# A change to a kernel

A Trainium2 kernel in raw Bass. Each change is traced through the code before it is run; then its result is given, and at the end why.

## The inputs

The reference program's inputs, by name, type and shape:

~~~text
x: float32 [4, 1024, 256]
ctx_2048: float32 [4, 77, 512]
mask_BxS2_ik0: int32 [4, 77]
L0_attn_Wq: float32 [256, 256]
L0_attn_bq: float32 [256]
L0_attn_Wk: float32 [256, 256]
L0_attn_bk: float32 [256]
L0_attn_Wv: float32 [256, 256]
L0_attn_bv: float32 [256]
L0_attn_Wo: float32 [256, 256]
L0_attn_bo: float32 [256]
L0_attn_ln_g: float32 [256]
L0_attn_ln_b: float32 [256]
L0_xattn_b: float32 [1]
L0_ffn_router_w: float32 [256, 8]
L0_ffn_up_w: float32 [8, 256, 1024]
L0_ffn_down_w: float32 [8, 1024, 256]
~~~

## The kernel

This version passes the check below. Parts that the changes do not touch are left out, as marked.

~~~python
import math
from contextlib import ExitStack
import concourse.bass as bass
from concourse import mybir
F32 = mybir.dt.float32
F16 = mybir.dt.float16
BF16 = mybir.dt.bfloat16
I32 = mybir.dt.int32
ALU = mybir.AluOpType
ACT = mybir.ActivationFunctionType
AX_X = mybir.AxisListType.X
SUM = bass.bass_isa.ReduceOp.add
P = 128
B, N, C = 4, 1024, 256
CC = C // P
TB = N // P
NT = B * TB
LH, LD = 16, 16
HPC = P // LD
XH, XD = 8, 32
XPC = P // XD
KEYS = 77
# ... lines 23 to 25 left out
SLOTS = 256
# ... lines 27 to 30 left out
UBANKS = 4
# ... lines 32 to 41 left out
MASKED = -1e30
# ... lines 43 to 53 left out
HT = TB // HALVES
KG = 4
# ... lines 56 to 82 left out
def bank_uses():
    tr, sm, big = {}, {}, {}
    def use(table, *key):
        table[key] = len(table)
# ... lines 87 to 92 left out
    for s in range(STEPS):
        a, after = first_tile(s), first_tile(s + 1)
        c0, c1, c2, c3, c4 = (chain_tile(s, d) for d in range(5))
# ... lines 96 to 101 left out
        if c0 is not None:
            use(tr, "q", c0)
        if a is not None:
            use(big, "qkv", a)
# ... lines 106 to 113 left out
        if c0 is not None:
            use(sm, "out", c0)
# ... lines 116 to 120 left out
        if closing(s) is not None:
            use(sm, "kb", closing(s))
# ... lines 123 to 128 left out
            use(sm, "rt", c4)
        if closing(s) is not None:
            for c in range(CC):
                use(sm, "st", closing(s), c)
        for half in range(HALVES):
            b, i = divmod(s - HALF_STEPS[half], TB + 1)
            if i == 1 and 0 <= b < B:
                use(sm, "pos", b, half)
# ... lines 137 to 142 stand in the diff
    slots = nc.dram_tensor("slot_records", [EXP * CAP, REC], I32, kind="Internal").ap()
    with ExitStack() as all_:
        def keep(name, shape, dt):
            return all_.enter_context(nc.sbuf_tensor(name, shape, dt))
        k = {
            "wu": keep("w_up", [P, EXP, 2, CC, HID], F16),
            "wd": keep("w_down", [P, EXP, 2, HC, C], F16),
            "wpow": keep("w_pow", [P, 2 * EXP], F32),
# ... lines 151 to 161 left out
def attention(nc, k, rows, acc, slots, x, ctx, mask, Wq, bq, Wk, bk, Wv, bv, Wo, bo, ln_g, ln_b, xb, router, up, down):
    st = ExitStack()
    with st:
        def sb(name, shape, dt=F32):
            return st.enter_context(nc.sbuf_tensor(name, shape, dt))
        def ps(name, shape, dt=F32):
            return st.enter_context(nc.psum_tensor(name, shape, dt))
        def sem(name):
            return st.enter_context(nc.semaphore(name))
        ident, ones, nhalf, counted = k["ident"], k["ones"], k["nhalf"], k["counted"]
        QK = sb("QK", [P, TB, 2 * C])
        V = sb("V", [P, TB, CC, P + 1])
# ... lines 174 to 179 left out
        wqkv = sb("wqkv", [P, CC, 3 * C])
        woT = sb("woT", [P, CC, C])
        bias = sb("bias", [P, 3 * C])
        cvec = sb("cvec", [P, C])
        xT = sb("xinT", [P, CC, P])
# ... lines 185 to 190 left out
        bsel = sb("bsel", [P, HPC])
        state = sb("state", [P, CC, P + HPC])
# ... lines 193 to 198 left out
        pr = sb("pr", [P, XH, KEYS])
        pT = sb("pT", [P, FCH, P])
        rw = sb("rw", [P, CC, EXP])
        gb = sb("gb", [P, 2, CC])
        bcol = sb("bcol", [P, 1])
        kmx = sb("kmx", [P, C])
        kdiag = sb("kdiag", [P, CC, P])
        km2 = sb("km2", [P, CC])
# ... lines 207 to 212 stand in the diff
        rstd = sb("rstd", [P, 3, 4])
        xm = sb("xm", [P, 2, XH])
        xmb = sb("xmb", [P, 2, XH])
        xr8 = sb("xr8", [P, 2, XH])
        L = sb("L", [P, TB, EXP])
        lm = sb("lm", [P, TB])
        le = sb("le", [P, TB, EXP])
        cmpa = sb("cmpa", [P, HT, EXP, EXP], BF16)
# ... lines 221 to 225 left out
        before = sb("before", [P, P])
# ... lines 227 to 243 left out
        w_nat = QK[:, :, :].rearrange("p t c -> p (t c)")[:, 0:4 * CC * C].rearrange("p (w o c) -> p w o c", w=4, o=CC)
        slots_init = k["wu"][:, 0].rearrange("p s c h -> p (s c h)").bitcast(I32).rearrange("p (s w) -> p s w", w=REC)
        zeros = k["wu"][:, 1].rearrange("p s c h -> p (s c h)").bitcast(F32)[:, 0:C]
        spare = QK[:, :, :].rearrange("p t c -> p (t c)")
# ... lines 248 to 257 left out
        made, table_step = sem("made"), sem("table_step")
        setup_loaded, setup_loaded2 = sem("setup_loaded"), sem("setup_loaded2")
        consts, zeros_ready, zeros_stored = sem("consts"), sem("zeros_ready"), sem("zeros_stored")
        slots_made, slots_cleared = sem("slots_made"), sem("slots_cleared")
        xa_loaded = [sem(f"xa_loaded{i}") for i in range(2)]
        xres_loaded = [sem(f"xres_loaded{i}") for i in range(2)]
        acc_stored = [sem(f"acc_stored{i}") for i in range(3)]
        rows_stored = [sem(f"rows_stored{i}") for i in range(2)]
        scattered = [sem(f"scattered{h}") for h in range(HALVES)]
        ctx_loaded, mask_loaded, w_loaded, vx_loaded = sem("ctx_loaded"), sem("mask_loaded"), sem("w_loaded"), sem("vx_loaded")
        tr_ready, tr_copied = sem("tr_ready"), sem("tr_copied")
        sm_ready, sm_free = sem("sm_ready"), sem("sm_free")
# ... lines 270 to 277 stand in the diff
        mv_ready = [sem(f"mv_ready{i}") for i in range(3)]
        ve_ready = [sem(f"ve_ready{i}") for i in range(3)]
        rstd_ready = [sem(f"rstd_ready{i}") for i in range(3)]
        z_ready, x1_ready, x2_ready = sem("z_ready"), sem("x1_ready"), sem("x2_ready")
        xm_ready, xmb_ready, p_ready, xr8_ready, r2_ready = (
            sem("xm_ready"), sem("xmb_ready"), sem("p_ready"), sem("xr8_ready"), sem("r2_ready"))
        hi_ready, lo_ready = sem("hi_ready"), sem("lo_ready")
        route_step, le_shift, le_ready, counted_ready = sem("route_step"), sem("le_shift"), sem("le_ready"), sem("counted_ready")
        records_step, records_ready = sem("records_step"), sem("records_ready")
        wsq_ready, wstep, wsc_ready, whi_ready, w_split = (
            sem("wsq_ready"), sem("wstep"), sem("wsc_ready"), sem("whi_ready"), sem("w_split"))
# ... lines 289 to 293 left out
        def tr_bank(key):
            return trans[TR[key] % 2]
        def sm_bank(key):
            return small[SM[key] % 2]
        def big_bank(key):
            return big[BIG[key] % 2]
        def staging(n):
            if n < 2 * EXP - 1:
                return k["wd"][:, EXP - 1].rearrange("p s c h -> p (s c h)").bitcast(F32)
            return V[:, :, :, :].rearrange("p t c m -> p (t c m)")[:, 0:CC * HID]
        block = st.enter_context(nc.Block())
        @block.sync
        def _(sp):
# ... lines 307 to 310 left out
            for w, vec in enumerate((bq, bk, bv)):
                sp.dma_start(bias[:, w * C:(w + 1) * C], vec.partition_broadcast(P)).then_inc(setup_loaded2, 16)
# ... lines 313 to 320 left out
            def load_residual(g):
                if g >= 2:
                    sp.wait_ge(sm_free, SM["wo", g - 2] + 1)
                sp.dma_start(XRES[:, g % 2, :], x_in[g]).then_inc(xres_loaded[g % 2], 16)
            def load_context(b):
                if b >= 1:
                    sp.wait_ge(sm_ready, SM["kt", b - 1, CC - 1] + 1)
# ... lines 328 to 330 left out
            def load_values(b):
                if b == 0:
                    sp.wait_ge(consts, CONST_STEPS)
                else:
                    sp.wait_ge(sm_ready, SM["pv", TB * b - 1] + 1)
                for c, p, h, key, n in SEGMENTS:
                    sp.dma_start(vx[p:p + n, c, h - SPAN[c][0], 0:XD], ctx[b, key:key + n, C + h * XD:C + (h + 1) * XD]).then_inc(vx_loaded, 16)
# ... lines 338 to 347 left out
            def load_piece(n):
# ... lines 349 to 353 left out
                src = (up_in, down_in)[n % 2][n // 2]
                sp.dma_start(staging(n).rearrange("p (c h) -> p c h", c=src.shape[1]), src).then_inc(w_loaded, 16)
# ... lines 356 to 385 left out
        def _(pool):
            n = [0]
            def done(ins):
                n[0] += 1
                ins.then_inc(consts, 1)
# ... lines 391 to 395 left out
            done(pool.memset(V[:, :, :, P:P + 1], 1.0))
# ... lines 397 to 409 left out
            for tile, heads, d in ((hsel, XPC, XD), (bsel, HPC, LD)):
# ... lines 411 to 415 left out
            for c in range(CC):
                done(pool.tensor_copy(state[:, c, P:P + HPC], bsel[:, :]))
# ... lines 418 to 433 left out
            def inverse_deviation(kind, g):
                pool.wait_ge(mv_ready[kind], g + 1)
                at = g % 4
                pool.tensor_scalar(ve[:, kind, at:at + 1], mv[:, kind, at, 1:2], LN_EPS, None, ALU.add).then_inc(ve_ready[kind], 1)
                pool.wait_ge(ve_ready[kind], g + 1)
                pool.tensor_tensor(rstd[:, kind, at:at + 1], ve[:, kind, at:at + 1], nhalf[:, 0:1], ALU.pow).then_inc(rstd_ready[kind], 1)
            def residual_bias(g):
                pool.wait_ge(xres_loaded[g % 2], 16 * (g // 2 + 1))
                if g == 0:
                    pool.wait_ge(sm_free, SM["cv", CC - 1] + 1)
                pool.tensor_tensor(XRES[:, g % 2, :], XRES[:, g % 2, :], cvec[:, :], ALU.add).then_inc(xc_ready, 1)
            def second_residual(g):
                pool.wait_ge(x1_ready, g + 1)
                pool.wait_ge(sm_free, SM["pv", g] + 1)
                pool.tensor_tensor(X2[:, g % 3, :], X2[:, g % 3, :], X1[:, g % 3, :], ALU.add).then_inc(r2_ready, 1)
            def mask_row(b):
                pool.wait_ge(mask_loaded, 16 * (b + 1))
                pool.tensor_scalar(mrow[:, :], mint[:, :], -1.0, 1.0, ALU.mult, ALU.add).then_inc(mask_step, 1)
                pool.wait_ge(mask_step, b + 1)
                if b >= 1:
                    pool.wait_ge(big_ready, BIG["lg", TB * b - 1] + 1)
                for h in range(XPC):
                    ins = pool.tensor_scalar(mbf[:, h, :], mrow[:, :], MASKED, None, ALU.mult)
                ins.then_inc(mask_ready, 1)
# ... lines 458 to 462 left out
            for s in range(STEPS):
                c0, c1, c3, c4 = (chain_tile(s, d) for d in (0, 1, 3, 4))
# ... lines 465 to 467 left out
                if c0 is not None:
                    inverse_deviation(0, c0)
# ... lines 470 to 499 left out
        def _(act):
            for w in range(4):
                for o in range(CC):
                    act.wait_ge(tr_ready, TR["w", w, o] + 1)
                    dst = wqkv[:, :, w * C + o * P:w * C + (o + 1) * P] if w < 3 else woT[:, :, o * P:(o + 1) * P]
                    act.activation(dst, tr_bank(("w", w, o))[:, 0:CC, :], ACT.Copy).then_inc(tr_copied, 1)
            def copy_turned(dst, kind, g, scale=1.0):
                act.wait_ge(tr_ready, TR[kind, g] + 1)
                act.activation(dst[:, :, :], tr_bank((kind, g))[:, 0:CC, :], ACT.Copy, scale=scale).then_inc(tr_copied, 1)
            def copy_probs(kind, g):
                rows_, at, n = (P, 0, 4) if kind == "pa" else (FLAT - 4 * P, 4, 1)
                act.wait_ge(tr_ready, TR[kind, g] + 1)
                if g >= 1:
                    act.wait_ge(sm_ready, SM["pv", g - 1] + 1)
                act.activation(pT[0:rows_, at:at + n, :], tr_bank((kind, g))[0:rows_, 0:n, :], ACT.Copy).then_inc(tr_copied, 1)
# ... lines 515 to 520 left out
            def split_high(n):
                act.wait_ge(wsc_ready, n + 1)
                act.activation(high_place(n), staging(n), ACT.Copy, scale=wsc[:, 0:1]).then_inc(whi_ready, 1)
            def shares(b, half):
                act.wait_ge(le_shift, HALVES * b + half + 1)
                at = slice(HT * half, HT * (half + 1))
                act.activation(le[:, at, :], le[:, at, :], ACT.Exp).then_inc(le_ready, 1)
            copy_turned(xT, "x", 0)
            for s in range(STEPS):
                a, after = first_tile(s), first_tile(s + 1)
                c0, c1, c2, c3, c4 = (chain_tile(s, d) for d in range(5))
                if c1 is not None:
# ... lines 533 to 538 stand in the diff
                    copy_turned(xT, "x", after)
                for half in range(HALVES):
                    b, i = divmod(s - HALF_STEPS[half] - 1, TB + 1)
                    if i == 0 and 0 <= b < B:
                        shares(b, half)
                if a is not None:
                    act.wait_ge(qs_ready, a + 1)
                    act.activation(QK[:, a % TB, 0:C], QK[:, a % TB, 0:C], ACT.Exp).then_inc(qe_ready, 1)
                n, odd = divmod(s - FIRST_PIECE, 2)
                if odd == 1 and 0 <= n < 2 * EXP:
                    split_high(n)
                if c3 is not None:
                    copy_probs("pa", c3)
                    copy_probs("pb", c3)
# ... lines 553 to 562 stand in the diff
                    act.wait_ge(x2_ready, c4 + 1)
                    if c4 >= 2:
                        act.wait_ge(rows_stored[c4 % 2], 16 * (c4 // 2))
                    act.activation(XR[:, c4 % 2, 0:C], X2[:, c4 % 3, :], ACT.Copy, scale=XSCALE).then_inc(hi_ready, 1)
                    copy_turned(x2T, "x2", c4)
                if c2 is not None:
                    act.wait_ge(big_free, BIG["lg", c2] + 1)
                    act.activation(pr[:, :, :], pr[:, :, :], ACT.Exp).then_inc(p_ready, 1)
# ... lines 571 to 573 left out
        def _(dve):
            def small_wait(key):
                dve.wait_ge(sm_ready, SM[key] + 1)
                return sm_bank(key)
            dve.wait_ge(setup_loaded2, 16 * 8)
            dve.wait_ge(consts, ONES_MADE)
            for c in range(CC):
                dve.tensor_scalar(kdiag[:, c, :], ones[:, :], gb[:, 1, c:c + 1], None, ALU.mult).then_inc(lnbb_ready, 1)
            for c in range(CC):
                cv = small_wait(("cv", c))
                dve.tensor_tensor(cvec[:, c * P:(c + 1) * P], cv[:, 0:P], cvec[:, c * P:(c + 1) * P], ALU.add).then_inc(sm_free, 1)
            for c in range(CC):
                dve.tensor_scalar(woT[:, c, :], woT[:, c, :], gb[:, 0, c:c + 1], None, ALU.mult).then_inc(woT_ready, 1)
            def scale(n):
                at = k["wpow"][:, n:n + 1]
                norm2 = small_wait(("nm", n))
                dve.tensor_scalar(wcl[:, :], norm2[:, 0:1], 1e-30, None, ALU.max).then_inc(sm_free, 1)
                dve.wait_ge(sm_free, SM["nm", n] + 1)
                dve.tensor_scalar(wcl[:, :].bitcast(I32), wcl[:, :].bitcast(I32), 1, EXPONENT, ALU.logical_shift_right, ALU.bitwise_and).then_inc(wstep, 1)
                dve.wait_ge(wstep, 3 * n + 1)
                dve.tensor_scalar(at, wcl[:, :], ROOT_BIAS, None, ALU.mult).then_inc(wstep, 1)
# ... lines 595 to 597 left out
                dve.tensor_scalar(wsc[:, :], wrp[:, :], WTARGET, None, ALU.mult).then_inc(wsc_ready, 1)
            def split_low(n):
# ... lines 600 to 602 left out
                dve.scalar_tensor_tensor(out=at[:, 1, :], in0=staging(n), scalar=wsc[:, 0:1], in1=at[:, 0, :],
                                         op0=ALU.mult, op1=ALU.subtract).then_inc(w_split, 1)
            def sums(kind, g, src):
                dve.bn_stats(stat[:, kind, g % 2, :], src).then_inc(stat_ready[kind], 1)
            def moments(kind, g):
                dve.wait_ge(stat_ready[kind], g + 1)
                dve.bn_aggr(mv[:, kind, g % 4, :], stat[:, kind, g % 2, :]).then_inc(mv_ready[kind], 1)
            def norm(kind, g, tile, ready):
                dve.wait_ge(rstd_ready[kind], g + 1)
                dve.tensor_scalar(tile, tile, mv[:, kind, g % 4, 0:1], rstd[:, kind, g % 4:g % 4 + 1], ALU.subtract, ALU.mult).then_inc(ready, 1)
            def key_blocks(b):
                for c in range(CC):
                    kt = small_wait(("kt", b, c))
                    dve.tensor_tensor(kbd[:, c, :, :], kt[:, 0:KEYS].unsqueeze(1).to_broadcast([P, XPC, KEYS]),
                                      hsel[:, :].unsqueeze(2).to_broadcast([P, XPC, KEYS]), ALU.mult).then_inc(sm_free, 1)
            def take_qkv(g):
# ... lines 619 to 630 stand in the diff
                    dve.wait_ge(kmx_ready, g)
                    dve.tensor_tensor(kmx[:, :], kmx[:, :], QK[:, i, C:2 * C], ALU.max).then_inc(kmx_ready, 1)
                dve.wait_ge(qm_ready, g + 1)
                dve.tensor_tensor(q3, q3, qm[:, g % 2, :].unsqueeze(2).to_broadcast([P, LH, LD]), ALU.subtract).then_inc(qs_ready, 1)
            def key_maximum(b):
                km = small_wait(("km", b))
                dve.tensor_reduce(km2[:, :], km[:, 0:C].rearrange("p (c t) -> p c t", c=CC), AX_X, ALU.max).then_inc(sm_free, 1)
                dve.wait_ge(sm_free, SM["km", b] + 1)
                for c in range(CC):
# ... lines 640 to 658 stand in the diff
                Lh, lmh = L[:, at, :], lm[:, at]
                lj = Lh.unsqueeze(2).to_broadcast([P, HT, EXP, EXP])
                le_ = Lh.unsqueeze(3).to_broadcast([P, HT, EXP, EXP])
                r0 = ROUTE_STEPS * (HALVES * b + half)
                dve.tensor_reduce(lmh, Lh, AX_X, ALU.max).then_inc(route_step, 1)
                dve.tensor_tensor(cmpa[:, :, :, :], lj, le_, ALU.is_gt).then_inc(route_step, 1)
                dve.tensor_tensor(cmpb[:, :, :, :], lj, le_, ALU.is_equal).then_inc(route_step, 1)
                dve.wait_ge(route_step, r0 + 1)
                dve.tensor_tensor(le[:, at, :], Lh, lmh.unsqueeze(2).to_broadcast([P, HT, EXP]), ALU.subtract).then_inc(le_shift, 1)
                dve.wait_ge(route_step, r0 + 3)
                dve.tensor_tensor(cmpb[:, :, :, :], cmpb[:, :, :, :], lower[:, :, :].unsqueeze(1).to_broadcast([P, HT, EXP, EXP]), ALU.mult).then_inc(route_step, 1)
                dve.wait_ge(route_step, r0 + 4)
                dve.tensor_tensor(cmpa[:, :, :, :], cmpa[:, :, :, :], cmpb[:, :, :, :], ALU.add).then_inc(route_step, 1)
                dve.wait_ge(route_step, r0 + 5)
                dve.tensor_reduce(rk[:, at, :], cmpa[:, :, :, :], AX_X, ALU.add).then_inc(route_step, 1)
                dve.wait_ge(route_step, r0 + 6)
                dve.tensor_scalar(counted[:, :, 1:HT + 1].rearrange("p e t -> p t e"), rk[:, at, :], float(TOPK), None, ALU.is_lt).then_inc(route_step, 1)
                dve.tensor_tensor(eqs[:, :, :, :], rk[:, at, :].unsqueeze(2).to_broadcast([P, HT, TOPK, EXP]),
                                  jc[:, :, :].unsqueeze(1).to_broadcast([P, HT, TOPK, EXP]), ALU.is_equal).then_inc(route_step, 1)
                dve.wait_ge(route_step, r0 + 7)
                dve.tensor_tensor_scan(cum[:, :, :].rearrange("p e t -> p (e t)"), reset[:, :, :].rearrange("p e t -> p (e t)"),
                                       counted[:, :, :].rearrange("p e t -> p (e t)"), 0.0, ALU.mult, ALU.add).then_inc(route_step, 1)
                dve.wait_ge(route_step, r0 + 9)
                dve.tensor_copy(counted[:, :, 0], cum[:, :, HT]).then_inc(counted_ready, 1)
            def gates(b, half):
# ... lines 684 to 686 left out
                dve.scalar_tensor_tensor(out=le[:, at, :], in0=rk[:, at, :], scalar=float(TOPK), in1=le[:, at, :],
                                         op0=ALU.is_lt, op1=ALU.mult).then_inc(route_step, 1)
                dve.wait_ge(route_step, r0 + 10)
                dve.tensor_reduce(gsum[:, 0, at], le[:, at, :], AX_X, ALU.add).then_inc(route_step, 1)
                pos = small_wait(("pos", b, half))[:, 0:EXP * HT].rearrange("p (e t) -> p e t", e=EXP)
                dve.tensor_tensor(posx[:, :, :], pos, ebase[:, :].unsqueeze(2).to_broadcast([P, EXP, HT]), ALU.add).then_inc(sm_free, 1)
                dve.wait_ge(route_step, r0 + 11)
                dve.reciprocal(gsum[:, 1, at], gsum[:, 0, at]).then_inc(route_step, 1)
                dve.wait_ge(sm_free, SM["pos", b, half] + 1)
                dve.tensor_tensor(prods[:, :, :, :], eqs[:, :, :, :], posx[:, :, :].rearrange("p e t -> p t e").unsqueeze(2).to_broadcast([P, HT, TOPK, EXP]),
                                  ALU.mult).then_inc(route_step, 1)
                dve.wait_ge(route_step, r0 + 12)
                dve.tensor_tensor(le[:, at, :], le[:, at, :], gsum[:, 1, at].unsqueeze(2).to_broadcast([P, HT, EXP]), ALU.mult).then_inc(route_step, 1)
                dve.wait_ge(route_step, r0 + 13)
                dve.tensor_reduce(posf[:, :, :], prods[:, :, :, :], AX_X, ALU.add).then_inc(route_step, 1)
# ... lines 702 to 704 left out
                dve.tensor_tensor(prods[:, :, :, :], eqs[:, :, :, :], le[:, at, :].unsqueeze(2).to_broadcast([P, HT, TOPK, EXP]), ALU.mult).then_inc(route_step, 1)
                dve.tensor_copy(posi[:, half, :], posf[:, :, :].rearrange("p t j -> p (t j)")).then_inc(records_step, 1)
                dve.tensor_scalar(recs[:, half, :, :, 0], tokbase[:, :].unsqueeze(2).to_broadcast([P, HT, TOPK]), float(b * N + half * HT * P), None,
                                  ALU.add).then_inc(records_step, 1)
                dve.wait_ge(route_step, r0 + 16)
                dve.wait_ge(records_step, 2 * (HALVES * b + half + 1))
                dve.tensor_reduce(recs[:, half, :, :, 1].bitcast(F32), prods[:, :, :, :], AX_X, ALU.add).then_inc(records_ready, 1)
            def tile_tables():
                n = [0]
                def done(ins):
                    n[0] += 1
                    ins.then_inc(table_step, 1)
# ... lines 717 to 719 left out
                dve.tensor_scalar(steps[:, :], iof[:, 0:PER], float(SLOTS), None, ALU.mult).then_inc(table_step, 1)
# ... lines 721 to 723 left out
                dve.tensor_scalar(fac[:, 0, :], wp[:, :, 0], 1.0 / (XSCALE * WTARGET), None, ALU.mult).then_inc(table_step, 1)
                dve.scalar_tensor_tensor(out=fac[:, 2, :], in0=wp[:, :, 0], scalar=1.0 / (HTARGET * WTARGET),
                                         in1=wp[:, :, 1], op0=ALU.mult, op1=ALU.mult).then_inc(table_step, 1)
                dve.wait_ge(table_step, 2)
                dve.tensor_scalar(fac[:, 1, :], iv[:, :, 0], HTARGET, None, ALU.mult).then_inc(table_step, 1)
                n[0] = 5
                counts = small_wait(("cnt",))
                done(dve.tensor_tensor(cmpt[:, :, :], counts[:, 0:EXP].unsqueeze(2).to_broadcast([P, EXP, PER]),
                                       steps[:, :].unsqueeze(1).to_broadcast([P, EXP, PER]), ALU.is_gt))
                done(dve.tensor_reduce(tiles[:, :], cmpt[:, :, :], AX_X, ALU.add))
                done(dve.tensor_tensor_scan(endt[:, :], ones[:, 0:EXP], tiles[:, :], 0.0, ALU.mult, ALU.add))
                done(dve.tensor_tensor(past[:, :, 1:EXP], iof[:, 0:ETILES].unsqueeze(2).to_broadcast([P, ETILES, EXP - 1]),
                                       endt[:, 0:EXP - 1].unsqueeze(1).to_broadcast([P, ETILES, EXP - 1]), ALU.is_ge))
                done(dve.tensor_reduce(te[:, :], past[:, :, 1:EXP + 1], AX_X, ALU.add))
                done(dve.tensor_tensor(hot[:, :, :], past[:, :, 0:EXP], past[:, :, 1:EXP + 1], ALU.subtract))
                done(dve.tensor_tensor(start[:, :], endt[:, :], tiles[:, :], ALU.subtract))
                done(dve.scalar_tensor_tensor(out=first[:, :], in0=start[:, :], scalar=-float(SLOTS), in1=expert_slot[:, :], op0=ALU.mult, op1=ALU.add))
                done(dve.tensor_tensor(parts[:, :, :], hot[:, :, :], first[:, :].unsqueeze(1).to_broadcast([P, ETILES, EXP]), ALU.mult))
                done(dve.tensor_reduce(slot_sum[:, :], parts[:, :, :], AX_X, ALU.add))
                done(dve.scalar_tensor_tensor(out=k["tile_slot"][:, :], in0=iof[:, :], scalar=float(SLOTS), in1=slot_sum[:, :], op0=ALU.mult, op1=ALU.add))
                done(dve.tensor_copy(k["tile_expert"][:, :], te[:, :]))
                for f, dst in enumerate((k["up_scale"], k["h_scale"], k["y_scale"])):
                    done(dve.tensor_tensor(parts[:, :, :], hot[:, :, :], fac[:, f, :].unsqueeze(1).to_broadcast([P, ETILES, EXP]), ALU.mult))
                    done(dve.tensor_reduce(dst[:, :], parts[:, :, :], AX_X, ALU.add))
            for s in range(STEPS):
                a = first_tile(s)
                c0, c1, c2, c3, c4 = (chain_tile(s, d) for d in range(5))
                n, odd = divmod(s - FIRST_PIECE, 2)
                piece = n if odd == 1 and 0 <= n < 2 * EXP else None
                close = closing(s)
# ... lines 754 to 758 left out
                if close is not None:
                    key_maximum(close)
# ... lines 761 to 766 left out
                if c0 is not None:
                    o = small_wait(("out", c0))[:, 0:CC * (P + HPC)].rearrange("p (c m) -> p c m", c=CC)
                    rd = rden[:, c0 % 2, :].rearrange("p (c h) -> p c h", c=CC)
                    dve.reciprocal(rd, o[:, :, P:P + HPC]).then_inc(rden_ready, 1)
                if c0 is not None:
                    dve.wait_ge(rden_ready, c0 + 1)
                    dve.tensor_tensor(Z[:, :].rearrange("p (c h d) -> p c h d", c=CC, h=HPC),
                                      o[:, :, 0:P].rearrange("p c (h d) -> p c h d", h=HPC),
                                      rd.unsqueeze(3).to_broadcast([P, CC, HPC, LD]), ALU.mult).then_inc(sm_free, 1)
                if c1 is not None:
# ... lines 777 to 780 left out
                    dve.tensor_tensor(X1[:, c1 % 3, :], y[:, 0:C], XRES[:, c1 % 2, :], ALU.add).then_inc(sm_free, 1)
                if c0 is not None:
                    dve.wait_ge(sm_free, SM["out", c0] + 1)
                    sums(0, c0, Z[:, :])
                if c1 is not None:
                    dve.wait_ge(sm_free, SM["wo", c1] + 1)
                    sums(1, c1, X1[:, c1 % 3, :])
                if c0 is not None:
                    moments(0, c0)
                if c1 is not None:
                    moments(1, c1)
                if close is not None:
                    shift_keys(close)
                if c4 is not None:
                    norm(2, c4, X2[:, c4 % 3, :], x2_ready)
                if c2 is not None:
                    lg = big_bank(("lg", c2))[:, LOGIT0:LOGIT0 + XH * KEYS].rearrange("p (h k) -> p h k", h=XH)
                    dve.wait_ge(big_ready, BIG["lg", c2] + 1)
                    dve.tensor_reduce(xm[:, c2 % 2, :], lg, AX_X, ALU.max).then_inc(xm_ready, 1)
                if c0 is not None:
                    norm(0, c0, Z[:, :], z_ready)
                if c2 is not None:
                    dve.wait_ge(xm_ready, c2 + 1)
                    dve.tensor_scalar(xmb[:, c2 % 2, :], xm[:, c2 % 2, :], bcol[:, 0:1], None, ALU.add).then_inc(xmb_ready, 1)
                if c1 is not None:
                    norm(1, c1, X1[:, c1 % 3, :], x1_ready)
                if c2 is not None:
# ... lines 808 to 810 left out
                    dve.scalar_tensor_tensor(out=pr[:, :, :], in0=lg, scalar=bcol[:, 0:1],
                                             in1=xmb[:, c2 % 2, :].unsqueeze(2).to_broadcast([P, XH, KEYS]),
                                             op0=ALU.add, op1=ALU.subtract).then_inc(big_free, 1)
                if c3 is not None:
                    o = small_wait(("pv", c3))[:, 0:XH * (XD + 1)].rearrange("p (h m) -> p h m", h=XH)
                    dve.reciprocal(xr8[:, c3 % 2, :].unsqueeze(2), o[:, :, XD:XD + 1]).then_inc(xr8_ready, 1)
                if c4 is not None:
                    dve.wait_ge(hi_ready, c4 + 1)
                    dve.wait_ge(x2_ready, c4 + 1)
                    dve.scalar_tensor_tensor(out=XR[:, c4 % 2, C:2 * C], in0=X2[:, c4 % 3, :], scalar=XSCALE, in1=XR[:, c4 % 2, 0:C],
                                             op0=ALU.mult, op1=ALU.subtract).then_inc(lo_ready, 1)
                if c3 is not None:
# ... lines 823 to 825 left out
                    dve.tensor_tensor(X2[:, c3 % 3, :].rearrange("p (h d) -> p h d", h=XH), o[:, :, 0:XD],
                                      xr8[:, c3 % 2, :].unsqueeze(2).to_broadcast([P, XH, XD]), ALU.mult).then_inc(sm_free, 1)
                if c4 is not None:
                    lg8 = small_wait(("rt", c4))
                    dve.tensor_copy(L[:, c4 % TB, :], lg8[:, 0:EXP]).then_inc(sm_free, 1)
                if close is not None:
                    build_state(close)
# ... lines 833 to 851 left out
        def _(pe):
            def turn_into(key):
                pe.wait_ge(tr_copied, TR[key] - 1)
                return tr_bank(key)
            def turn(kind, g, src):
                dst = turn_into((kind, g))
                for c in range(CC):
                    ins = pe.transpose(dst[:, c, :], src[:, c * P:(c + 1) * P], ident[:, :])
                ins.then_inc(tr_ready, 1)
            def small_into(key):
                pe.wait_ge(sm_free, SM[key] - 1)
                return sm_bank(key)
# ... lines 864 to 869 stand in the diff
            for w in range(4):
                for o in range(CC):
                    use = TR["w", w, o]
                    if use >= 2:
                        pe.wait_ge(tr_copied, use - 1)
                    for c in range(CC):
                        ins = pe.transpose(trans[use % 2][:, c, :], w_nat[:, w, o, c * P:(c + 1) * P], ident[:, :])
                    ins.then_inc(tr_ready, 1)
# ... lines 878 to 881 left out
            for half in range(CC):
                for c in range(CC):
                    ins = pe.matmul(sm_bank(("cv", half))[:, 0:P], kdiag[:, c, :], woT[:, c, half * P:(half + 1) * P],
                                    start=(c == 0), stop=(c == CC - 1))
                ins.then_inc(sm_ready, 1)
            for s in range(STEPS):
                a, after = first_tile(s), first_tile(s + 1)
                c0, c1, c2, c3, c4 = (chain_tile(s, d) for d in range(5))
                close = closing(s)
                b, i = divmod(s - TB - 2, TB + 1)
                if i == 0 and 0 <= b < B:
                    pe.wait_ge(ctx_loaded, 16 * (b + 1))
                    for c in range(CC):
                        pe.transpose(small_into(("kt", b, c))[:, 0:KEYS], ctx_sb[:, c * P:(c + 1) * P], ident[0:KEYS, 0:KEYS]).then_inc(sm_ready, 1)
                if c1 is not None:
                    pe.wait_ge(z_ready, c1 + 1)
                    turn("z", c1, Z[:, :])
                if c0 is not None:
                    pe.wait_ge(qe_ready, c0 + 1)
                    turn("q", c0, QK[:, c0 % TB, 0:C])
                if a is not None:
# ... lines 903 to 911 stand in the diff
                    dst = small_into(("km", close))
                    for c in range(CC):
                        ins = pe.transpose(dst[:, c * P:(c + 1) * P], kmx[:, c * P:(c + 1) * P], ident[:, :])
                    ins.then_inc(sm_ready, 1)
                n, odd = divmod(s - FIRST_PIECE, 2)
                if odd == 1 and 0 <= n < 2 * EXP:
                    pe.wait_ge(wsq_ready, n + 1)
                    pe.matmul(small_into(("nm", n))[:, 0:1], ones[:, :], wsq[:, 0:1], start=True, stop=True).then_inc(sm_ready, 1)
                if c2 is not None:
                    pe.wait_ge(x1_ready, c2 + 1)
                    turn("x1", c2, X1[:, c2 % 3, :])
                if after is not None:
                    pe.wait_ge(xa_loaded[after % 2], 16 * (after // 2 + 1))
                    turn("x", after, XA[:, after % 2, :])
# ... lines 926 to 932 stand in the diff
                    ins.then_inc(sm_ready, 1)
                if c1 is not None:
                    pe.wait_ge(tr_copied, TR["z", c1] + 1)
                    if c1 == 0:
                        pe.wait_ge(woT_ready, CC)
                    dst = small_into(("wo", c1))
                    for c in range(CC):
                        ins = pe.matmul(dst[:, 0:C], zT[:, c, :], woT[:, c, :], start=(c == 0), stop=(c == CC - 1))
                    ins.then_inc(sm_ready, 1)
                if c3 is not None:
                    pe.wait_ge(p_ready, c3 + 1)
                    flat = pr[:, :, :].rearrange("p h k -> p (h k)")
                    for kind, chunks in (("pa", range(4)), ("pb", range(4, FCH))):
                        dst = turn_into((kind, c3))
                        for c in chunks:
                            n = min(P, FLAT - c * P)
                            ins = pe.transpose(dst[0:n, c % 4, :], flat[:, c * P:c * P + n], ident[:, :])
                        ins.then_inc(tr_ready, 1)
                if close is not None:
                    pe.wait_ge(kdiag_ready, CC * (close + 1))
                    pe.matmul(small_into(("kb", close))[:, 0:C], ones[:, :], kdiag[:, :, :].rearrange("p c t -> p (c t)"),
                              start=True, stop=True).then_inc(sm_ready, 1)
                if c2 is not None:
                    pe.wait_ge(tr_copied, TR["x1", c2] + 1)
                    if c2 % TB == 0:
                        pe.wait_ge(sm_free, SM["kt", c2 // TB, CC - 1] + 1)
                        pe.wait_ge(mask_ready, c2 // TB + 1)
                    logits = big_into(("lg", c2))
                    for c in range(CC):
                        dst = logits[:, LOGIT0 + c * XPC * KEYS:LOGIT0 + (c + 1) * XPC * KEYS]
                        pe.matmul(dst, x1T[:, c, :], kbd[:, c, :, :].rearrange("p h k -> p (h k)"), start=True, stop=False)
                        ins = pe.matmul(dst, one16[:, :], mbf[:, :, :].rearrange("p h k -> p (h k)"), start=False, stop=True)
                    ins.then_inc(big_ready, 1)
                if c3 is not None:
# ... lines 967 to 969 left out
                    dst = small_into(("pv", c3))
                    for c, (h0, h1) in enumerate(SPAN):
                        n = min(P, FLAT - c * P)
                        ins = pe.matmul(dst[:, h0 * (XD + 1):h1 * (XD + 1)], pT[0:n, c, :],
                                        vx[0:n, c, 0:h1 - h0, :].rearrange("p h d -> p (h d)"),
                                        start=(c == 0), stop=(c == FCH - 1), skip_group_check=True)
                    ins.then_inc(sm_ready, 1)
                if c4 is not None:
                    pe.wait_ge(x2_ready, c4 + 1)
                    turn("x2", c4, X2[:, c4 % 3, :])
                    pe.wait_ge(tr_copied, TR["x2", c4] + 1)
                    dst = small_into(("rt", c4))
                    for c in range(CC):
# ... lines 983 to 989 stand in the diff
                        dst = small_into(("st", close, c))
                        for i in range(TB):
                            if c == 0 and i % (TB // KG) == 0:
                                pe.wait_ge(ke_ready, KG * close + i * KG // TB + 1)
                            ins = pe.matmul(dst[:, 0:P + 1], QK[:, i, C + c * P:C + (c + 1) * P], V[:, i, c, :], start=(i == 0), stop=(i == TB - 1))
                        ins.then_inc(sm_ready, 1)
                for half in range(HALVES):
                    b, i = divmod(s - HALF_STEPS[half], TB + 1)
                    if i == 1 and 0 <= b < B:
                        pe.wait_ge(counted_ready, HALVES * b + half + 1)
                        dst = small_into(("pos", b, half))[:, 0:EXP * HT]
                        pe.matmul(dst, before[:, :], counted[:, :, 1:HT + 1], start=True, stop=False)
                        pe.matmul(dst, ones[:, :], cum[:, :, 0:HT], start=False, stop=True).then_inc(sm_ready, 1)
            pe.matmul(small_into(("cnt",))[:, 0:EXP], ones[:, :], counted[:, :, 0], start=True, stop=True).then_inc(sm_ready, 1)
def experts(nc, k, rows, acc, slots):
    st = ExitStack()
    with st:
        def sb(name, shape, dt=F32):
            return st.enter_context(nc.sbuf_tensor(name, shape, dt))
        def ps(name, shape, dt=F32):
            return st.enter_context(nc.psum_tensor(name, shape, dt))
        def sem(name):
            return st.enter_context(nc.semaphore(name))
        rec = sb("rec", [P, RING, SB, REC], I32)
        xg = sb("xg", [P, 2, SB, ROW // 2])
        xT = sb("xT", [P, 2, 2 * CC, SLOTS], F16)
# ... lines 1016 to 1024 left out
        rec_loaded = [sem(f"rec_loaded{i}") for i in range(RING)]
        xg_loaded = [sem(f"xg_loaded{i}") for i in range(2)]
        y_added = [sem(f"y_added{i}") for i in range(2)]
        xt_ready, xt_copied, up_ready, gelu_ready = sem("xt_ready"), sem("xt_copied"), sem("up_ready"), sem("gelu_ready")
        hh_ready, hl_ready, down_ready, y_ready = sem("hh_ready"), sem("hl_ready"), sem("down_ready"), sem("y_ready")
        gate_ready, table_loaded = sem("gate_ready"), sem("warm_ready")
        block = st.enter_context(nc.Block())
# ... lines 1032 to 1045 left out
        def _(pool):
# ... lines 1047 to 1054 left out
            def result(t):
# ... lines 1056 to 1058 left out
                for j in range(SB):
                    pool.indirect_dma_start(acc, bass.IndirectOffsetOnAxis(ap=rec[:, t % RING, j, 0:1], axis=0),
                                            y[:, t % 2, j, :], None, compute_op=ALU.add).then_inc(y_added[t % 2], 16)
# ... lines 1062 to 1072 left out
        def _(pe):
            def row_transposes(t):
# ... lines 1075 to 1077 left out
                for q in range(2 * CC):
                    for j in range(SB):
                        ins = pe.transpose(xtile(t)[:, q, j * P:(j + 1) * P], xg[:, t % 2, j, q * P // 2:(q + 1) * P // 2].bitcast(F16), k["ident16"][:, :])
                ins.then_inc(xt_ready, 1)
            def expert_of(t):
                return pe.value_load(k["tile_expert"][0:1, t:t + 1], min_val=0, max_val=EXP - 1)
            def up_products(t):
# ... lines 1085 to 1087 left out
                for g in range(NG):
# ... lines 1089 to 1091 left out
                    for i in range(GRP):
                        m = (GRP * g + i) * P
                        n = 0
                        for c in range(CC):
                            for ws, xs in ((0, 0), (0, 1), (1, 0)):
                                ins = pe.matmul(psu[use % UBANKS][:, i * SLOTS:(i + 1) * SLOTS], w[:, ws, c, m:m + P], xT[:, t % 2, xs * CC + c, :],
                                                start=(n == 0), stop=(n == 3 * CC - 1))
                                n += 1
                    ins.then_inc(up_ready, 1)
            def down_products(t):
# ... lines 1102 to 1104 left out
                for j in range(SB):
# ... lines 1106 to 1108 left out
                    for c in range(HC):
                        for hs, ws in ((0, 0), (0, 1), (1, 0)):
                            ins = pe.matmul(ytile(t)[:, j, :], (hh, hl)[hs][:, t % 2, c, j * P:(j + 1) * P], w[:, ws, c, :],
                                            start=(n == 0), stop=(n == 3 * HC - 1))
                            n += 1
                    ins.then_inc(down_ready, 1)
# ... lines 1115 to 1124 left out
        def _(act):
# ... lines 1126 to 1133 left out
            def results(t):
# ... lines 1135 to 1138 left out
                for j in range(SB):
                    act.activation(y[:, t % 2, j, :], ytile(t)[:, j, :], ACT.Copy, scale=gate[:, t % 2, j:j + 1]).then_inc(y_ready, 1)
# ... lines 1141 to 1146 left out
        def _(dve):
            def take_rows(t):
# ... lines 1149 to 1151 left out
                dve.tensor_copy(xT[:, t % 2, :, :], xtile(t)).then_inc(xt_copied, 1)
# ... lines 1153 to 1155 left out
                dve.tensor_scalar(gate[:, t % 2, :], rec[:, t % RING, :, 1].bitcast(F32), k["y_scale"][:, t:t + 1], None, ALU.mult).then_inc(gate_ready, 1)
            def halves(t):
                if t >= 2:
                    dve.wait_ge(down_ready, SB * (t - 1))
                for g in range(NG):
# ... lines 1161 to 1164 left out
                    dve.tensor_scalar(hi, h[:, use % UBANKS, :], k["h_scale"][:, t:t + 1], None, ALU.mult).then_inc(hh_ready, 1)
# ... lines 1166 to 1174 left out
def last_norm(nc, k, acc, out):
    st = ExitStack()
    with st:
        def sem(name):
            return st.enter_context(nc.semaphore(name))
# ... lines 1180 to 1263 left out
~~~

## The check

Each version is built for the chip and then run in the instruction-level simulator with its race detector on. The run must end, and the outputs must be finite and agree with the reference within bounds. A version can fail by a data race, a semaphore race, a deadlock, NaN or inf, wrong values, a read of memory that it has not written, or a refusal by the build. The simulator fills memory that was never written with NaN and refuses most reads of bytes that still belong to an earlier tile.

## Change 1, to the kernel above

~~~diff
--- before.py
+++ after.py
@@ -137,6 +137,7 @@
     use(sm, "cnt")
     return tr, sm, big
 TR, SM, BIG = bank_uses()
+BIG_ORDER = list(BIG)
 def layer_kernel(nc, x, ctx, mask, Wq, bq, Wk, bk, Wv, bv, Wo, bo, ln_g, ln_b, xb, router, up, down, out):
     rows = nc.dram_tensor("token_rows", [ROWS, ROW // 2], F32, kind="Internal").ap()
     acc = nc.dram_tensor("token_sums", [ROWS, C], F32, kind="Internal").ap()
@@ -207,6 +208,7 @@
         qm = sb("qm", [P, 2, LH])
         rden = sb("rden", [P, 2, LH])
         rst = sb("rst", [P, CC])
+        sums_v = kdiag
         stat = sb("stat", [P, 3, 2, 6])
         mv = sb("mv", [P, 3, 4, 2])
         ve = sb("ve", [P, 3, 4])
@@ -270,8 +272,9 @@
         big_ready, big_free = sem("big_ready"), sem("big_free")
         lnbb_ready, woT_ready = sem("lnbb_ready"), sem("woT_ready")
         mask_step, mask_ready = sem("mask_step"), sem("mask_ready")
-        qk_ready, qm_ready, qs_ready, qe_ready, kmx_ready = (
-            sem("qk_ready"), sem("qm_ready"), sem("qs_ready"), sem("qe_ready"), sem("kmx_ready"))
+        kv_ready, qm_ready, qs_ready, qe_ready, kmx_ready = (
+            sem("kv_ready"), sem("qm_ready"), sem("qs_ready"), sem("qe_ready"), sem("kmx_ready"))
+        kdown_ready, state_ready = sem("kdown_ready"), sem("state_ready")
         kdiag_ready, ks_ready, ke_ready, rst_ready = sem("kdiag_ready"), sem("ks_ready"), sem("ke_ready"), sem("rst_ready")
         rden_ready, xc_ready = sem("rden_ready"), sem("xc_ready")
         stat_ready = [sem(f"stat_ready{i}") for i in range(3)]
@@ -533,6 +536,13 @@
                     copy_turned(zT, "z", c1)
                 if c0 is not None:
                     copy_turned(qT, "q", c0)
+                if a is not None:
+                    act.wait_ge(big_ready, BIG["qkv", a] + 1)
+                    if a >= TB:
+                        act.wait_ge(sm_ready, SM["st", a // TB - 1, CC - 1] + 1)
+                    src = big_bank(("qkv", a))
+                    act.activation(QK[:, a % TB, C:2 * C], src[:, 0:C], ACT.Copy).then_inc(kv_ready, 1)
+                    act.activation(V[:, a % TB, :, 0:P], src[:, C:2 * C].rearrange("p (c d) -> p c d", c=CC), ACT.Copy).then_inc(kv_ready, 1)
                 if c2 is not None:
                     copy_turned(x1T, "x1", c2, XD ** -0.5)
                 if after is not None:
@@ -553,10 +563,7 @@
                 b = closing(s)
                 if b is not None:
                     for q in range(KG):
-                        if q < KG - 1:
-                            act.wait_ge(ks_ready, (KG - 1) * b + q + 1)
-                        else:
-                            act.wait_ge(sm_free, SM["kb", b] + 1)
+                        act.wait_ge(ks_ready, KG * b + q + 1)
                         at = slice(q * TB // KG, (q + 1) * TB // KG)
                         act.activation(QK[:, at, C:2 * C], QK[:, at, C:2 * C], ACT.Exp).then_inc(ke_ready, 1)
                 if c4 is not None:
@@ -619,12 +626,11 @@
                 i = g % TB
                 src = big_bank(("qkv", g))
                 dve.wait_ge(big_ready, BIG["qkv", g] + 1)
-                dve.tensor_tensor(QK[:, i, :], src[:, 0:2 * C], bias[:, 0:2 * C], ALU.add).then_inc(qk_ready, 1)
-                dve.tensor_tensor(V[:, i, :, 0:P], src[:, 2 * C:3 * C].rearrange("p (c d) -> p c d", c=CC),
-                                  bias[:, 2 * C:3 * C].rearrange("p (c d) -> p c d", c=CC), ALU.add).then_inc(big_free, 1)
+                dve.tensor_tensor(QK[:, i, 0:C], src[:, 2 * C:3 * C], bias[:, 0:C], ALU.add).then_inc(big_free, 1)
                 q3 = QK[:, i, 0:C].rearrange("p (h d) -> p h d", h=LH)
-                dve.wait_ge(qk_ready, g + 1)
+                dve.wait_ge(big_free, BIG["qkv", g] + 1)
                 dve.tensor_reduce(qm[:, g % 2, :], q3, AX_X, ALU.max).then_inc(qm_ready, 1)
+                dve.wait_ge(kv_ready, 2 * g + 1)
                 if i == 0:
                     dve.tensor_copy(kmx[:, :], QK[:, i, C:2 * C]).then_inc(kmx_ready, 1)
                 else:
@@ -640,19 +646,26 @@
                     dve.tensor_scalar(kdiag[:, c, :], ident[:, :], km2[:, c:c + 1], None, ALU.mult).then_inc(kdiag_ready, 1)
             def shift_keys(b):
                 kb = small_wait(("kb", b))
+                bk_ = bias[:, C:2 * C]
+                dve.tensor_tensor(kmx[:, :], kb[:, 0:C], bk_, ALU.add).then_inc(sm_free, 1)
+                dve.wait_ge(sm_free, SM["kb", b] + 1)
+                dve.tensor_tensor(kmx[:, :], kmx[:, :], bk_, ALU.subtract).then_inc(kdown_ready, 1)
+                dve.wait_ge(kdown_ready, b + 1)
                 for q in range(KG):
                     at = slice(q * TB // KG, (q + 1) * TB // KG)
-                    dve.tensor_tensor(QK[:, at, C:2 * C], QK[:, at, C:2 * C], kb[:, 0:C].unsqueeze(1).to_broadcast([P, TB // KG, C]), ALU.subtract
-                                      ).then_inc(ks_ready if q < KG - 1 else sm_free, 1)
+                    dve.tensor_tensor(QK[:, at, C:2 * C], QK[:, at, C:2 * C], kmx[:, :].unsqueeze(1).to_broadcast([P, TB // KG, C]), ALU.subtract
+                                      ).then_inc(ks_ready, 1)
             def build_state(b):
                 for c in range(CC):
                     sp_ = small_wait(("st", b, c))
                     dve.reciprocal(rst[:, c:c + 1], sp_[:, P:P + 1]).then_inc(rst_ready, 1)
                     dve.wait_ge(rst_ready, CC * b + c + 1)
-                    dve.scalar_tensor_tensor(out=state[:, c, 0:P].rearrange("p (h d) -> p h d", h=HPC),
-                                             in0=sp_[:, 0:P].rearrange("p (h d) -> p h d", h=HPC), scalar=rst[:, c:c + 1],
-                                             in1=bsel[:, :].unsqueeze(2).to_broadcast([P, HPC, LD]),
-                                             op0=ALU.mult, op1=ALU.mult).then_inc(sm_free, 1)
+                    dve.scalar_tensor_tensor(out=sums_v[:, c, :], in0=sp_[:, 0:P], scalar=rst[:, c:c + 1],
+                                             in1=bias[:, 2 * C + c * P:2 * C + (c + 1) * P], op0=ALU.mult, op1=ALU.add).then_inc(sm_free, 1)
+                for c in range(CC):
+                    dve.wait_ge(sm_free, SM["st", b, c] + 1)
+                    dve.tensor_tensor(state[:, c, 0:P].rearrange("p (h d) -> p h d", h=HPC), sums_v[:, c, :].rearrange("p (h d) -> p h d", h=HPC),
+                                      bsel[:, :].unsqueeze(2).to_broadcast([P, HPC, LD]), ALU.mult).then_inc(state_ready, 1)
             def choose(b, half):
                 at = slice(HT * half, HT * (half + 1))
                 dve.wait_ge(sm_free, SM["rt", TB * b + HT * (half + 1) - 1] + 1)
@@ -864,6 +877,9 @@
             def big_into(key):
                 if BIG[key] >= 2:
                     pe.wait_ge(big_free, BIG[key] - 1)
+                    kind, g = BIG_ORDER[BIG[key] - 2]
+                    if kind == "qkv":
+                        pe.wait_ge(kv_ready, 2 * (g + 1))
                 return big_bank(key)
             pe.wait_ge(consts, IDENT_MADE)
             pe.wait_ge(setup_loaded, 16 * 4)
@@ -903,9 +919,9 @@
                     pe.wait_ge(tr_copied, TR["x", a] + 1)
                     dst = big_into(("qkv", a))
                     for c in range(CC):
-                        pe.matmul(dst[:, 0:2 * C], xT[:, c, :], wqkv[:, c, 0:2 * C], start=(c == 0), stop=(c == CC - 1))
+                        pe.matmul(dst[:, 0:2 * C], xT[:, c, :], wqkv[:, c, C:3 * C], start=(c == 0), stop=(c == CC - 1))
                     for c in range(CC):
-                        ins = pe.matmul(dst[:, 2 * C:3 * C], xT[:, c, :], wqkv[:, c, 2 * C:3 * C], start=(c == 0), stop=(c == CC - 1))
+                        ins = pe.matmul(dst[:, 2 * C:3 * C], xT[:, c, :], wqkv[:, c, 0:C], start=(c == 0), stop=(c == CC - 1))
                     ins.then_inc(big_ready, 1)
                 if close is not None:
                     pe.wait_ge(kmx_ready, TB * (close + 1))
@@ -926,7 +942,7 @@
                 if c0 is not None:
                     pe.wait_ge(tr_copied, TR["q", c0] + 1)
                     if c0 % TB == 0:
-                        pe.wait_ge(sm_free, SM["st", c0 // TB, CC - 1] + 1)
+                        pe.wait_ge(state_ready, CC * (c0 // TB + 1))
                     dst = small_into(("out", c0))
                     for c in range(CC):
                         ins = pe.matmul(dst[:, c * (P + HPC):(c + 1) * (P + HPC)], qT[:, c, :], state[:, c, :], start=True, stop=True)
@@ -983,7 +999,7 @@
                         ins = pe.matmul(dst[:, 0:EXP], x2T[:, c, :], rw[:, c, :], start=(c == 0), stop=(c == CC - 1))
                     ins.then_inc(sm_ready, 1)
                 if close is not None:
-                    pe.wait_ge(big_free, BIG["qkv", TB * (close + 1) - 1] + 1)
+                    pe.wait_ge(kv_ready, 2 * TB * (close + 1))
                     if close == 0:
                         pe.wait_ge(consts, CONST_STEPS)
                     for c in range(CC):
~~~

### Trace

1. The diff in order:
- `BIG_ORDER = list(BIG)`: inverse of the table of big PSUM uses.
- `sums_v = kdiag`: second name for the [P, 2, P] buffer.
- Semaphores: `qk_ready` becomes `kv_ready`; `kdown_ready` and `state_ready` are added.
- ScalarE, per tile: two Copy activations from the qkv bank into the key half of `QK` and into `V`, two increments of `kv_ready`.
- ScalarE at closing: four waits on `ks_ready`, none on `sm_free`.
- `take_qkv`: VectorE takes only queries from `src[:, 2*C:3*C]`, increments `big_free`, waits for `kv_ready`.
- `shift_keys`: rewrites `kmx` as (kb + bk) - bk, then subtracts it from the keys.
- `build_state`: adds bv through `sums_v`, masks into `state`, increments `state_ready`.
- `big_into`: additional `kv_ready` wait.
- TensorE: columns reordered to k, v, q; `out` waits on `state_ready`; `st` waits on `kv_ready`.

2. Columns. `wqkv[:, :, w*C...]` holds q, k, v for w = 0, 1, 2. The first matmul takes `wqkv[:, c, C:3*C]`, so dst 0:256 is k and 256:512 is v. The second takes `0:C`, so dst 512:768 is q. ScalarE reads `src[:, 0:C]` as K and `src[:, C:2*C]` as V; VectorE reads `src[:, 2*C:3*C]` with `bias[:, 0:C]`, which the loop over `(bq, bk, bv)` filled with bq. All match. Each matmul writes at most 512 fp32, one bank.

3. Do ScalarE and VectorE now collide in a bank? Both start on `big_ready` for the same tile. K and V are columns 0 to 511, the first 2 KiB; q starts at column 512, the next 2 KiB. The declaration of `big` is left out, but a 512-column matmul at column 0 fits one bank only if the tensor starts on a bank boundary. The engines read different banks, which the Trainium skill's PSUM page allows. TensorE increments `big_ready` on the last matmul, and matmuls complete in order.

4. Can TensorE overwrite a big buffer before both readers finish? The table gives qkv0 use 0, qkv1 use 1, qkv2 use 2. For qkv2: `big_free >= 1` and `BIG_ORDER[0]` is qkv0, so `kv_ready >= 2`. With logits interleaved, a qkv use may follow (qkv, lg); the use two back is that earlier qkv, and `2 * (g + 1)` covers both its copies. If it is lg, only VectorE reads it and `big_free` covers it. VectorE gives one `big_free` per qkv and one per lg, as before, so `BIG["qkv", g] + 1` is the exact count. Closed.

5. First trips on the destination side. At g = 0, `w_nat` overlays `QK`. ScalarE has consumed all eight weight transposes, and TensorE issued them before qkv0, so nothing still reads `w_nat`. The ones column `V[..., P:P+1]` is disjoint from `0:P`. VectorE waits `kv_ready >= 1` before copying K0 into `kmx`. At g = 7 it waits for 15, the K copy of tile 7. ScalarE is strict FIFO, so the count identifies K before V.

6. Batch change. Tile 8 overwrites slot 0. ScalarE waits for `sm_ready` at `SM["st", 0, 1] + 1`, so TensorE has read all keys and values of batch 0. The old VectorE key accesses precede that by `ks_ready`, then `ke_ready`, then `st`. Tile 31 waits on `SM["st", 2, 1]`. The query half of slot 0 is written by VectorE after `big_ready` of qkv8, and `turn("q", c0)` stands before that matmul in TensorE's order. Closed.

7. Does the ScalarE wait on `st` cause deadlock? Only if tile TB*(b+1) is taken in or before the closing step b. `first_tile` and `closing` are in omitted lines. The printed steps repeat with period `TB + 1`. The old `take_qkv` had no wait against `st` readers in its body, whereas `build_state`, last in the closing step, waits for them. A tile of the next batch taken during closing would already have overwritten their data. The gap of one step per batch fits both facts. The `st` matmuls need closing-step Exp operations, which ScalarE issues in that step, before the next step's copies.

8. Does the new placement inside a ScalarE step block? Before qkv(a), TensorE needs z and q transposes. ScalarE copies z and q before waiting for qkv(a), and xT for a was copied one step earlier. TensorE's x1 and next-x transposes come later, as do their ScalarE copies. VectorE waits for K of the same tile; ScalarE does not need VectorE's qs until after that copy. `big_into` needs only older copies: for qkv11 after qkv10 and lg0, that is qkv10. No cycle.

9. Is `kmx` still live when `shift_keys` overwrites it? TensorE transposed it for `km`, and `key_maximum` waited on `sm_ready` for `km`. The add is followed by a wait on `sm_free` at kb + 1, the subtract by `kdown_ready >= b + 1`, so no VectorE read after write is bare. The next batch restarts `kmx` with `tensor_copy`, after the shifting reads by `ks_ready`, then `ke_ready`, then `st`, which `build_state` waits for. With no tile in the closing step, no running maximum is lost. Four key blocks give `ks_ready` 4b + 1 to 4b + 4, which ScalarE waits for exactly.

10. Does `sums_v` destroy a live `kdiag`? The last outside reader is the `kb` matmul; `shift_keys` waits for its `sm_ready` before `build_state` runs. The next `key_maximum` follows the masking read by `state_ready`, then the `out` matmuls, whose `sm_ready` VectorE waits for. Inside `build_state`, each `sums_v[:, c, :]` write increments `sm_free`, and the mask operation waits for `SM["st", b, c] + 1`. For c = 0 the count may already be one higher, which still implies c = 0 is done. Operands are one PSUM tensor, one pointer scalar and one SBUF tensor, legal.

11. Does `out` read a complete `state`? VectorE increments `state_ready` twice per batch; TensorE waits for 2, 4, 6, 8. Overwriting `state` for batch 1 comes after VectorE consumed the preceding `out` results. The Pool-written columns `P:P + HPC` are covered by `consts, CONST_STEPS` before the first `st`. The `st` waits of 16, 32, 48, 64 on `kv_ready` cover the V tiles; `ke_ready` covers the keys.

12. Are the values the same? bk is constant over tokens and cancels in exp(k - max)/sum; the rounding in (kb + bk) - bk is common to all tokens and cancels with the sum column. Normalised weights sum to 1, so adding bv after multiplying by the reciprocal equals adding it to V. bv varies along the free axis, as `bias[:, 2*C + c*P...]` does; masking comes after the addition. `bias` is loaded under `setup_loaded2 >= 128`.

13. Other users of `V` and `QK` as `staging` and `spare` wait in omitted lines. A staging load ordered after the last `st` is also ordered after ScalarE's V writes, since `st` waits on `kv_ready`.

14. Weighing: no fault is found. The riskiest new access is ScalarE's write of the next batch's K and V over tiles read by `st`; `act.wait_ge(sm_ready, SM["st", a // TB - 1, CC - 1] + 1)` closes it, and the reuse of the PSUM buffer is closed by `pe.wait_ge(kv_ready, 2 * (g + 1))`. The forecast is a pass, with remaining doubt in the omitted step functions and aliases.

Verdict before the run: it passes the check (chance of passing: 90 in 100).

### Result

The version passed the check. It also gave the right result on a Trainium2 chip.

## Why change 1 passed

A near version failed with a data race:

~~~text
PsumBankConflict: PSUM bank conflict (core 0): Activation READ(big0) and the earlier DVE READ(big0) both use PSUM bank 4, partitions 0-31, and nothing orders them: the earlier instruction is DVE instruction #7 and engine Activation is only synchronized with DVE instructions through #2.
Prior Instruction I-2597 : DVE TensorTensor wait:S[big_ready]>=1 out=[dt.float32@QK_set:[[4096, 128], [1, 256]]] in=[dt.float32@big0_set:[[1024, 128], [1, 256]], dt.float32@bias_set:[[768, 128], [1, 256]]] op=AluOpType.add  update:S[big_free]++1
[cut]
~~~

From that version to this one:

~~~diff
--- before.py
+++ after.py
@@ -542,6 +542,6 @@
                         act.wait_ge(sm_ready, SM["st", a // TB - 1, CC - 1] + 1)
                     src = big_bank(("qkv", a))
-                    act.activation(QK[:, a % TB, C:2 * C], src[:, C:2 * C], ACT.Copy).then_inc(kv_ready, 1)
-                    act.activation(V[:, a % TB, :, 0:P], src[:, 2 * C:3 * C].rearrange("p (c d) -> p c d", c=CC), ACT.Copy).then_inc(kv_ready, 1)
+                    act.activation(QK[:, a % TB, C:2 * C], src[:, 0:C], ACT.Copy).then_inc(kv_ready, 1)
+                    act.activation(V[:, a % TB, :, 0:P], src[:, C:2 * C].rearrange("p (c d) -> p c d", c=CC), ACT.Copy).then_inc(kv_ready, 1)
                 if c2 is not None:
                     copy_turned(x1T, "x1", c2, XD ** -0.5)
@@ -627,5 +627,5 @@
                 src = big_bank(("qkv", g))
                 dve.wait_ge(big_ready, BIG["qkv", g] + 1)
-                dve.tensor_tensor(QK[:, i, 0:C], src[:, 0:C], bias[:, 0:C], ALU.add).then_inc(big_free, 1)
+                dve.tensor_tensor(QK[:, i, 0:C], src[:, 2 * C:3 * C], bias[:, 0:C], ALU.add).then_inc(big_free, 1)
                 q3 = QK[:, i, 0:C].rearrange("p (h d) -> p h d", h=LH)
                 dve.wait_ge(big_free, BIG["qkv", g] + 1)
@@ -920,7 +920,7 @@
                     dst = big_into(("qkv", a))
                     for c in range(CC):
-                        pe.matmul(dst[:, 0:2 * C], xT[:, c, :], wqkv[:, c, 0:2 * C], start=(c == 0), stop=(c == CC - 1))
+                        pe.matmul(dst[:, 0:2 * C], xT[:, c, :], wqkv[:, c, C:3 * C], start=(c == 0), stop=(c == CC - 1))
                     for c in range(CC):
-                        ins = pe.matmul(dst[:, 2 * C:3 * C], xT[:, c, :], wqkv[:, c, 2 * C:3 * C], start=(c == 0), stop=(c == CC - 1))
+                        ins = pe.matmul(dst[:, 2 * C:3 * C], xT[:, c, :], wqkv[:, c, 0:C], start=(c == 0), stop=(c == CC - 1))
                     ins.then_inc(big_ready, 1)
                 if close is not None:
~~~

The change lets ScalarE and VectorE read one `qkv` tile at once. Both are released by the same count, `BIG["qkv", a] + 1` on `big_ready`, and nothing orders them against each other. It holds because of column layout. `pe.matmul(dst[:, 0:2 * C], ..., wqkv[:, c, C:3 * C], ...)` puts K and V in columns 0 to 511, one full 2 KiB bank, and the second matmul puts Q in 512 to 767, the next bank. ScalarE reads `src[:, 0:C]` and `src[:, C:2 * C]`; VectorE reads `src[:, 2 * C:3 * C]`.

The near version kept the order Q, K, V. VectorE then read Q at `src[:, 0:C]` while ScalarE read K at `src[:, C:2 * C]`, disjoint columns of the same bank. The message names VectorE's I-2597, with `big0_set` and `bias_set` inputs, and an Activation READ, both in bank 4; the Activation is likely the K copy, since its own line is cut. The rule is in the message and in the Trainium skill's PSUM page: two engines must not access one bank and quadrant together, reads included. In the kernel before the change, VectorE alone read the tile, so the question did not arise.

Reuse of the buffer is guarded by `pe.wait_ge(kv_ready, 2 * (g + 1))` beside the `big_free` wait.

The trace in hindsight. The forecast was right. Step 3 decided it: it placed K and V in one bank, Q in the next, and set the two engines against the bank rule. Recounted: `setup_loaded2` 128, `kv_ready` waits 16, 32, 48, 64, `state_ready` waits 2, 4, 6, 8, and tile 31 waiting on `SM["st", 2, 1]` all agree with the code. Step 3's bank alignment was inferred; the message's bank 4 and row of 1024 elements fit it. Step 7 inferred the gap of one step per batch from periods, because `first_tile` and `closing` are left out, and placed `build_state` last although lines after it are left out. Step 13 rested on left-out waits. The pass in the simulator and the right result on the chip settle both doubts for this run's schedule.

To carry over. When part of a PSUM tile's evacuation moves to a second engine under the same ready semaphore, work out the 2 KiB bank of every column range each engine reads. Disjoint columns are not enough: unordered readers need different banks or quadrants, and the writer must wait for both before reuse.
